# A change to a kernel

A Trainium2 kernel in raw Bass. Each change is traced through the code before it is run; then its result is given, and at the end why.

## The inputs

From the reference program:

~~~python
kernel_name = 'mk_conv_attn_hybrid_d4_conv_nchw1024_r4_160d8e'
~~~

The reference program's inputs, by name, type and shape:

~~~text
x: float32 [16, 256, 14, 14]
L0_conv_w1: float32 [64, 256, 1, 1]
L0_conv_b1: float32 [64]
L0_conv_g1: float32 [64]
L0_conv_be1: float32 [64]
L0_conv_w2: float32 [64, 64, 3, 3]
L0_conv_b2: float32 [64]
L0_conv_g2: float32 [64]
L0_conv_be2: float32 [64]
L0_conv_w3: float32 [256, 64, 1, 1]
L0_conv_b3: float32 [256]
L0_conv_g3: float32 [256]
L0_conv_be3: float32 [256]
L0_conv_residual_scale: float32 [1]
L1_conv_Wf: float32 [64, 256]
L1_conv_bf: float32 [64]
L1_conv_gf: float32 [64]
L1_conv_btf: float32 [64]
L1_conv_mf: float32 [64]
L1_conv_vf: float32 [64]
L1_conv_Wg: float32 [64, 256]
L1_conv_bg: float32 [64]
L1_conv_gg: float32 [64]
L1_conv_btg: float32 [64]
L1_conv_mg: float32 [64]
L1_conv_vg: float32 [64]
L1_conv_Wh: float32 [64, 256]
L1_conv_bh: float32 [64]
L1_conv_Wv: float32 [256, 64]
L1_conv_bv: float32 [256]
L2_attn_w_attn: float32 [256, 768]
L2_attn_b_attn: float32 [768]
L2_attn_w_proj: float32 [256, 256]
L2_attn_b_proj: float32 [256]
L2_ffn_norm_w: float32 [256]
L2_ffn_wq: float32 [256, 512]
L2_ffn_keys: float32 [8, 64, 2, 32]
L2_ffn_expert_down: float32 [4096, 256]
L2_ffn_expert_up: float32 [4096, 256]
L3_attn_Wq: float32 [256, 128]
L3_attn_Wk: float32 [256, 128]
L3_attn_Wv: float32 [256, 128]
L3_attn_Wout: float32 [128, 256]
L3_attn_bout: float32 [256]
L3_ffn_router_w: float32 [256, 8]
L3_ffn_w1: float32 [8, 256, 1024]
L3_ffn_b1: float32 [8, 1024]
L3_ffn_w2: float32 [8, 1024, 256]
L3_ffn_b2: float32 [8, 256]
~~~

## The kernel

This version passes the check below. Parts that the changes do not touch are left out, as marked.

~~~python
import concourse.bass as bass
from concourse import mybir
from contextlib import ExitStack
F32 = mybir.dt.float32
BF16 = mybir.dt.bfloat16
U32 = mybir.dt.uint32
ALU = mybir.AluOpType
ACT = mybir.ActivationFunctionType
LN_EXP = "natural_log_exp_and_others"
AX_X = mybir.AxisListType.X
LN_EPS, RMS_EPS = 1e-5, 1e-5
P = 128
B, C, HI, WI = 16, 256, 14, 14
HW = HI * WI
NT = B * HW
KC = C // P
TH = HW // 2
def wait(eng, semaphore, value):
    if isinstance(value, int) and value <= 0:
        return
    eng.wait_ge(semaphore, value)
def steps(eng, n, body):
    body(0)
    if n > 1:
        with eng.Fori(1, n) as i:
            body(i)
class Chain:
    def __init__(self, eng, semaphore):
        self.eng, self.sem = eng, semaphore
        self.base, self.k, self.start, self.per = 0, 0, 0, None
    def turn(self, n, units=1):
        if isinstance(n, int) and n == 0:
            self.start, self.k = self.k, 0
            self.base = self.start
        else:
# ... lines 36 to 38 left out
            self.base, self.k = self.start + n * (self.per // units), 0
# ... lines 40 to 42 left out
    def wait(self, but=0):
        self.eng.wait_ge(self.sem, self.base + self.k - but)
class Scope:
# ... lines 46 to 55 left out
    def sb(self, name, shape, dt=F32):
        return self.ctx.enter_context(self.nc.sbuf_tensor(f"{self.name}_{name}", shape, dt))
    def ps(self, name, shape=(P, 512), dt=F32):
        return self.ctx.enter_context(self.nc.psum_tensor(f"{self.name}_{name}_ps", list(shape), dt))
    def sem(self, name):
        s = self.nc.alloc_semaphore(f"{self.name}_{name}")
        self.sems.append(s)
        return s
# ... lines 64 to 67 left out
def constants(nc, S):
    ident = S.sb("ident", [P, P])
    mean_w = S.sb("mean_w", [P, P])
    filled, done = S.sem("filled"), S.sem("ident_done")
    with nc.Block() as block:
        @block.gpsimd
        def _(pool):
            nc.gpsimd.memset(ident[:, :], 0.0).then_inc(filled, 1)
            nc.gpsimd.memset(mean_w[:, :], 1.0 / C).then_inc(done, 1)
            pool.wait_ge(filled, 1)
            nc.gpsimd.affine_select(out=ident[:, :], in_=ident[:, :], compare_op=ALU.not_equal, fill=1.0,
                                    base=0, pattern=[[-1, P]], channel_multiplier=1).then_inc(done, 1)
            pool.wait_ge(done, 2)
    return ident, mean_w
def layer_norm(nc, name, x, xn, mean_w, eps, norm_w=None, rms_eps=None, copy_dram=None):
    N = 392
    var_scale = 1.0 if norm_w is None else 1.0 + rms_eps
    with Scope(nc, name) as S:
        eps_col = S.sb("eps", [P, 1])
        xs = [S.sb(f"xs{p}", [P, N]) for p in range(2)]
        sq = [S.sb(f"sq{p}", [P, KC, N]) for p in range(2)]
        ss = [S.sb(f"ss{p}", [P, N]) for p in range(2)]
        lnv = [S.sb(f"lnv{p}", [P, N]) for p in range(2)]
        rs = [S.sb(f"rs{p}", [P, N]) for p in range(2)]
        mean_ps = [S.ps(f"mean{p}") for p in range(2)]
        var_ps = [S.ps(f"var{p}") for p in range(2)]
        summed, mean_ready, centred, squared = S.sem("summed"), S.sem("mean_ready"), S.sem("centred"), S.sem("squared")
        sq_summed = S.sem("sq_summed")
        var_ready, ln_ready, rs_ready, normed = S.sem("var_ready"), S.sem("ln_ready"), S.sem("rs_ready"), S.sem("normed")
# ... lines 97 to 99 left out
        n_turns = NT // N // 2
        block = S.block()
        def tok(t, n):
            return t[:, :, bass.ds(n * N, N)] if not isinstance(n, int) else t[:, :, n * N:(n + 1) * N]
        @block.sync
        def _(sp):
# ... lines 106 to 108 left out
            if copy_dram is not None:
                def body(n):
                    sp.wait_ge(normed, n + 1)
                    sp.dma_start(copy_dram[:, :, bass.ds(n * N, N)].rearrange("k p t -> p k t"), tok(xn, n)).then_inc(stored, 16)
                steps(sp, NT // N, body)
                sp.wait_ge(stored, 16 * (NT // N))
        @block.tensor
        def _(pe):
            def mean(n, p):
                pe.wait_ge(summed, n + 1)
                wait(pe, centred, n - 1)
                nc.tensor.matmul(mean_ps[p][:, 0:N], mean_w[:, :], xs[p][:, :], start=True, stop=True).then_inc(mean_ready, 1)
            def variance(n, p):
                pe.wait_ge(sq_summed, n + 1)
                wait(pe, ln_ready, n - 1)
                nc.tensor.matmul(var_ps[p][:, 0:N], mean_w[:, :], ss[p][:, :], start=True, stop=True).then_inc(var_ready, 1)
            for p in range(2):
                mean(p, p)
            def body(i):
                for p in range(2):
                    variance(2 * i + p, p)
                    mean(2 * i + p + 2, p)
            steps(pe, n_turns - 1, body)
            for p in range(2):
                variance(NT // N - 2 + p, p)
        @block.scalar
        def _(act):
            act.preload_act_table_set(LN_EXP)
            def body(i):
# ... lines 138 to 142 left out
                for p in range(2):
                    n = 2 * i + p
                    act.wait_ge(consts, 1)
                    act.wait_ge(var_ready, n + 1)
                    nc.scalar.activation(lnv[p][:, :], var_ps[p][:, 0:N], ACT.Ln, scale=var_scale,
                                         bias=eps_col[:, 0:1]).then_inc(ln_ready, 1)
                    act.wait_ge(ln_ready, n + 1)
                    wait(act, normed, n - 1)
                    nc.scalar.activation(rs[p][:, :], lnv[p][:, :], ACT.Exp, scale=-0.5).then_inc(rs_ready, 1)
            steps(act, n_turns, body)
        @block.vector
        def _(dve):
            nc.vector.memset(eps_col[:, :], eps if norm_w is None else eps * rms_eps).then_inc(consts, 1)
            if norm_w is not None:
                dve.wait_ge(nw_loaded, 16)
            def add_halves(n, p):
                wait(dve, mean_ready, n - 1)
                xc = tok(x, n)
                nc.vector.tensor_tensor(xs[p][:, :], xc[:, 0, :], xc[:, 1, :], ALU.add).then_inc(summed, 1)
            def centre(n, p):
                dve.wait_ge(mean_ready, n + 1)
                nc.vector.tensor_tensor(tok(xn, n), tok(x, n), mean_ps[p][:, 0:N].unsqueeze(1).broadcast_to([P, KC, N]),
                                        ALU.subtract).then_inc(centred, 1)
            def add_squares(n, p):
                dve.wait_ge(squared, n + 1)
                wait(dve, var_ready, n - 1)
                nc.vector.tensor_tensor(ss[p][:, :], sq[p][:, 0, :], sq[p][:, 1, :], ALU.add).then_inc(sq_summed, 1)
            def scale(n, p):
                dve.wait_ge(rs_ready, n + 1)
                for k in range(KC):
                    xk = tok(xn, n)[:, k, :]
                    if norm_w is None:
                        ins = nc.vector.tensor_tensor(xk, xk, rs[p][:, :], ALU.mult)
                    else:
                        ins = nc.vector.scalar_tensor_tensor(xk, xk, nw[:, k:k + 1], rs[p][:, :], ALU.mult, ALU.mult)
                ins.then_inc(normed, 1)
            for p in range(2):
                add_halves(p, p)
            for p in range(2):
                centre(p, p)
            def body(i):
                for p in range(2):
                    n = 2 * i + p
                    add_halves(n + 2, p)
                    add_squares(n, p)
                for p in range(2):
                    n = 2 * i + p
                    centre(n + 2, p)
                    scale(n, p)
            steps(dve, n_turns - 1, body)
            for p in range(2):
                add_squares(NT // N - 2 + p, p)
            for p in range(2):
                scale(NT // N - 2 + p, p)
def l0_conv(nc, x_dram, w, x, ident):
# ... lines 198 to 365 stand in the diff
            def link(ins):
# ... lines 367 to 420 stand in the diff
    SCALE = MID ** -0.5
    with Scope(nc, "l1") as S:
        wn = S.sb("wn", [MID, 3, C])
        wvn = S.sb("wvn", [P, KC, MID])
        wt = S.sb("wt", [P, KC, 3, MID])
        wvt = S.sb("wvt", [MID, C])
        col = S.sb("col", [MID, 2, 5])
        bh = S.sb("bh", [MID, 1])
        bv = S.sb("bv", [P, KC])
        eps_col = S.sb("eps", [MID, 1])
        lnv, rstd = S.sb("lnv", [MID, 2]), S.sb("rstd", [MID, 2])
        scale, shift, tmp = S.sb("scale", [MID, 2]), S.sb("shift", [MID, 2]), S.sb("tmp", [MID, 2])
        xi = [S.sb(f"xi{p}", [P, KC, HW]) for p in range(2)]
        fg = [S.sb(f"fg{p}", [MID, 2, HW]) for p in range(2)]
        ht = [S.sb(f"ht{p}", [TH, 2, MID]) for p in range(2)]
        nm = [S.sb(f"nm{p}", [TH, 2]) for p in range(2)]
        ex = [S.sb(f"ex{p}", [TH, 2, HW]) for p in range(2)]
        total = [S.sb(f"total{p}", [TH, 2]) for p in range(2)]
        inv = [S.sb(f"inv{p}", [TH, 2]) for p in range(2)]
        pn = [S.sb(f"pn{p}", [TH, 2, HW]) for p in range(2)]
        pt = [S.sb(f"pt{p}", [TH, 2, HW]) for p in range(2)]
        z = [S.sb(f"z{p}", [MID, HW]) for p in range(2)]
        a_ps = [S.ps(f"a{p}") for p in range(2)]
        s_ps = [S.ps(f"s{p}") for p in range(2)]
        h_ps, pt_ps = S.ps("h"), [S.ps(f"pt{p}") for p in range(2)]
        z_ps = S.ps("z")
        w_in, consts, w_turned, w_ready = S.sem("w_in"), S.sem("consts"), S.sem("w_turned"), S.sem("w_ready")
        ln_ready, rstd_ready, aff_ready, link_s = S.sem("ln_ready"), S.sem("rstd_ready"), S.sem("aff_ready"), S.sem("link")
        xi_in = [S.sem(f"xi_in{p}") for p in range(2)]
        fg_done, h_done, fg_ready, h_ready = S.sem("fg_done"), S.sem("h_done"), S.sem("fg_ready"), S.sem("h_ready")
        s_done, max_done, exp_done, inv_done, pn_ready = S.sem("s_done"), S.sem("max_done"), S.sem("exp_done"), S.sem("inv_done"), S.sem("pn_ready")
        t_done, pt_ready, z_done, z_ready, o_done, x_done = S.sem("t_done"), S.sem("pt_ready"), S.sem("z_done"), S.sem("z_ready"), S.sem("o_done"), S.sem("x_done")
        N_W = 4 + 10 + 2
        block = S.block()
        def image(t, n):
            return t[:, :, bass.ds(n * HW, HW)]
        def pairs(eng, body):
            def both(i):
                for p in range(2):
                    body(2 * i + p, p)
            steps(eng, B // 2, both)
        def loop(eng, both):
            both(0, False)
            with eng.Fori(1, B // 2 - 1) as i:
                both(i, False)
            both(B // 2 - 1, True)
        @block.sync
        def _(sp):
            for j, v in enumerate(("Wf", "Wg", "Wh")):
                sp.dma_start(wn[:, j, :], w[v]).then_inc(w_in, 16)
            sp.dma_start(wvn[:, :, :], w["Wv"].rearrange("(k p) c -> p k c", p=P)).then_inc(w_in, 16)
            for j, s in enumerate("fg"):
                for n, v in enumerate(("b", "g", "bt", "m", "v")):
                    sp.dma_start(col[:, j, n:n + 1], w[v + s].rearrange("(p a) -> p a", a=1)).then_inc(w_in, 16)
            sp.dma_start(bh[:, :], w["bh"].rearrange("(p a) -> p a", a=1)).then_inc(w_in, 16)
            sp.dma_start(bv[:, :], w["bv"].rearrange("(k p) -> p k", p=P), allow_slow_non_contiguous=True).then_inc(w_in, 16)
# ... lines 477 to 481 left out
        def _(pool):
            nc.gpsimd.memset(eps_col[:, :], EPS).then_inc(consts, 1)
        @block.tensor
        def _(pe):
            pe.wait_ge(w_in, 16 * N_W)
            for j in range(3):
                for k in range(KC):
                    mm = nc.tensor.transpose(a_ps[0][:, (3 * k + j) * MID:(3 * k + j + 1) * MID], wn[:, j, k * P:(k + 1) * P], ident[0:MID, 0:MID])
            for k in range(KC):
                mm = nc.tensor.transpose(a_ps[1][0:MID, k * P:(k + 1) * P], wvn[:, k, :], ident[:, :])
            mm.then_inc(w_turned, 1)
            pe.wait_ge(w_ready, 1)
# ... lines 494 to 514 left out
            def turn(n, p):
                pe.wait_ge(pn_ready, n + 1)
                wait(pe, pt_ready, n - 1)
                for t in range(2):
                    for u in range(2):
                        mm = nc.tensor.transpose(pt_ps[p][0:TH, u * HW + t * TH:u * HW + (t + 1) * TH], pn[p][:, t, u * TH:(u + 1) * TH],
                                                 ident[0:TH, 0:TH])
# ... lines 522 to 545 left out
        def _(act):
            act.preload_act_table_set(LN_EXP)
            act.wait_ge(w_in, 16 * N_W)
            act.wait_ge(consts, 1)
            nc.scalar.activation(lnv[:, :], col[:, :, 4], ACT.Ln, bias=eps_col[:, 0:1]).then_inc(ln_ready, 1)
            act.wait_ge(ln_ready, 1)
            nc.scalar.activation(rstd[:, :], lnv[:, :], ACT.Exp, scale=-0.5).then_inc(rstd_ready, 1)
            act.wait_ge(aff_ready, 1)
            def inputs_out(n, p):
                act.wait_ge(fg_done, n + 1)
                wait(act, s_done, n - 1)
                for j in range(2):
                    ins = nc.scalar.activation(fg[p][:, j, :], a_ps[p][0:MID, j * HW:(j + 1) * HW], ACT.Relu,
                                               scale=scale[:, j:j + 1], bias=shift[:, j:j + 1])
                ins.then_inc(fg_ready, 1)
            def mixed_out(n, p):
                act.wait_ge(h_done, n - p + 2)
                wait(act, z_done, n - 1)
                nc.scalar.activation(ht[p][:, :, :], h_ps[0:TH, 2 * p * MID:(2 * p + 2) * MID].rearrange("q (t m) -> q t m", t=2),
                                     ACT.Copy).then_inc(h_ready, 1)
# ... lines 566 to 568 left out
            def both(i, last):
                for p in range(2):
# ... lines 571 to 573 left out
                    for t in range(2):
                        ins = nc.scalar.activation(ex[p][:, t, :], s_ps[p][0:TH, t * HW:(t + 1) * HW], ACT.Exp, scale=SCALE,
                                                   bias=nm[p][:, t:t + 1], accum_out=total[p][:, t:t + 1])
# ... lines 577 to 580 left out
                for p in range(2):
# ... lines 582 to 584 left out
                    nc.scalar.activation(pt[p][:, :, :], pt_ps[p][0:TH, 0:2 * HW].rearrange("p (u t) -> p u t", u=2), ACT.Copy).then_inc(pt_ready, 1)
                for p in range(2):
# ... lines 587 to 589 left out
                    nc.scalar.activation(z[p][:, :], z_ps[0:MID, 0:HW], ACT.Identity, bias=bh[:, 0:1]).then_inc(z_ready, 1)
# ... lines 591 to 595 left out
        def _(dve):
            dve.wait_ge(w_turned, 1)
            nc.vector.tensor_copy(wt[:, :, :, :], a_ps[0][:, 0:KC * 3 * MID].rearrange("p (k j m) -> p k j m", k=KC, j=3))
            nc.vector.tensor_copy(wvt[:, :], a_ps[1][0:MID, 0:C]).then_inc(w_ready, 1)
            dve.wait_ge(w_in, 16 * N_W)
            dve.wait_ge(rstd_ready, 1)
            nc.vector.tensor_tensor(scale[:, :], col[:, :, 1], rstd[:, :], ALU.mult).then_inc(link_s, 1)
            nc.vector.tensor_tensor(tmp[:, :], col[:, :, 0], col[:, :, 3], ALU.subtract).then_inc(link_s, 1)
            dve.wait_ge(link_s, 2)
            nc.vector.tensor_tensor(tmp[:, :], tmp[:, :], scale[:, :], ALU.mult).then_inc(link_s, 1)
            dve.wait_ge(link_s, 3)
            nc.vector.tensor_tensor(shift[:, :], tmp[:, :], col[:, :, 2], ALU.add).then_inc(aff_ready, 1)
            def both(i):
                for p in range(2):
# ... lines 610 to 613 left out
                    nc.vector.tensor_scalar(nm[p][:, :], inv[p][:, :], -SCALE, None, ALU.mult).then_inc(max_done, 1)
# ... lines 615 to 631 left out
def attention(nc, name, x, xn, ident, heads, causal, q_scale, out_scale, load_w, w_out, b_qkv, b_out):
    D = 16
# ... lines 634 to 636 left out
    HR = 32
# ... lines 638 to 644 left out
    rows = [(0, 0, 1), (1, 1, 2)] if causal else [(0, 0, 2), (1, 2, 2)]
    with Scope(nc, name) as S:
# ... lines 647 to 670 left out
        w_in, c_in, consts, masked = S.sem("w_in"), S.sem("c_in"), S.sem("consts"), S.sem("masked")
# ... lines 672 to 708 left out
        def _(sp):
            load_w(sp, w_qkv, w_in)
            sp.wait_ge(w_cleared, 1)
            for j in range(P // HR):
                sp.dma_start(w_o[j * HR:j * HR + D, :, :], w_out.rearrange("(g j d) c -> j d g c", j=P // HR, d=D)[j]).then_inc(w_in, 16)
# ... lines 714 to 719 left out
            def stack(n, p):
# ... lines 721 to 723 left out
                for s in range(2):
                    sp.wait_ge(dumped[s], 16 * (n + 1))
                    for g, pair in enumerate(PAIRS):
                        for m in range(MT):
                            sp.dma_start(stacks[p][s][g * D:(g + 1) * D, m * GH:(m + 1) * GH, :],
                                         pieces_dram[s][pair[s], :, m, :].rearrange("(h d) t -> d h t", d=D)).then_inc(stacked[s], 16)
# ... lines 730 to 743 left out
        def _(pool):
# ... lines 745 to 748 left out
            nc.gpsimd.tensor_copy(ident_b[:, :], ident[0:TH, 0:TH]).then_inc(consts, 1)
# ... lines 750 to 752 left out
            nc.gpsimd.affine_select(out=pick_sum[:, :], in_=pick_sum[:, :], compare_op=ALU.not_equal, fill=1.0,
                                    base=-D, pattern=[[-HR, P // HR], [0, HR]], channel_multiplier=1).then_inc(consts, 1)
            nc.gpsimd.affine_select(out=mask_b[:, :, :], in_=mask_b[:, :, :], compare_op=ALU.is_ge, fill=1e30,
                                    base=0, pattern=[[0, 2], [-1, TH]], channel_multiplier=1).then_inc(consts, 1)
        @block.tensor
        def _(pe):
# ... lines 759 to 824 left out
            pe.wait_ge(w_in, 16 * (n_w + P // HR))
# ... lines 826 to 858 left out
            pe.wait_ge(x_done, B - 1)
# ... lines 860 to 863 left out
        def _(act):
            act.preload_act_table_set(LN_EXP)
            def projected(n, s):
                act.wait_ge((q_done, k_done)[s], n + 1)
                wait(act, cut[s], n)
                scale = (-q_scale, 1.0)[s]
                for m in range(MT):
                    if b_qkv is not None:
                        ins = nc.scalar.activation(full[s][:, m, :], io_ps[:, m * HW:(m + 1) * HW], ACT.Identity, scale=scale,
                                                   bias=(bq, bk)[s][:, m:m + 1])
# ... lines 874 to 883 left out
            def outputs_out(n, p, b):
                act.wait_ge(pv_done, n * heads + 8 * (b + 1))
                wait(act, proj_done, n)
                nc.scalar.activation(o[:, b, :], out_bank(p, b)[:, 0:2 * HW], ACT.Copy).then_inc(o_out, 1)
            def log_sums(n, b):
                act.wait_ge(spread, OB * n + b + 1)
                wait(act, rinv_ready, n)
                nc.scalar.activation(lns[:, b, :], io_ps[:, 0:2 * HW], ACT.Ln).then_inc(ln_done, 1)
            def inverse_sums(n):
                act.wait_ge(ln_done, OB * (n + 1))
                wait(act, o_ready, n)
                nc.scalar.activation(rinv[:, :, :], lns[:, :, :], ACT.Exp, scale=-1.0).then_inc(rinv_ready, 1)
            def turned_out(n, h):
                act.wait_ge(t_done, n * heads + h + 1)
                wait(act, pv_done, n * heads + h - 3)
                nc.scalar.activation(pt[h % 4][:, :], pt_ps[h % 2][0:TH, 0:SW], ACT.Copy).then_inc(pt_ready[h % 2], 1)
# ... lines 900 to 938 left out
        def _(dve):
            chain = Chain(dve, own)
            def cut_up(n, s):
# ... lines 942 to 949 left out
                last = nc.vector.tensor_tensor(pieces[s][:, 2, :, :], rest[:, :, :], pieces[s][:, 1, :, :], ALU.subtract)
# ... lines 951 to 963 left out
            def normalize(n):
                dve.wait_ge(rinv_ready, n + 1)
                nc.vector.scalar_tensor_tensor(o[:, :, :], o[:, :, :], out_scale, rinv[:, :, :], ALU.mult, ALU.mult).then_inc(o_ready, 1)
# ... lines 967 to 973 left out
            if b_qkv is not None:
                nc.vector.tensor_scalar(bq[:, :], bq[:, :], -q_scale, None, ALU.mult).then_inc(bias_scaled, 1)
# ... lines 976 to 998 left out
def l2_weights(w_attn):
    def load(sp, w_qkv, w_in):
        if sp is None:
            return 1
        sp.dma_start(w_qkv[:, :, :], w_attn.rearrange("(k p) n -> p k n", p=P)).then_inc(w_in, 16)
# ... lines 1004 to 1012 left out
def peer_ffn(nc, x, xn_dram, w, ident):
    NH, NK, DK, TOP = 8, 64, 32, 16
# ... lines 1015 to 1017 left out
    NTILE = 2
# ... lines 1019 to 1021 left out
    J = 32
# ... lines 1023 to 1029 left out
    with Scope(nc, "peer") as S:
# ... lines 1031 to 1061 left out
        w_in, d_in, w_turned = S.sem("w_in"), S.sem("d_in"), S.sem("w_turned")
# ... lines 1063 to 1070 left out
        pad = S.sb("pad", [1, 1 + NTILE])
        block = S.block()
        NPAIR = J // 2
# ... lines 1074 to 1108 left out
        def _(pool):
# ... lines 1110 to 1116 left out
            def chunk(n, p, last):
                for hb in range(LATE, NHB):
                    for q in range(4):
                        pool.wait_ge(m_copied, 4 * (NHB - LATE) * n + 4 * (hb - LATE) + q + 1)
                        ts = slice(hb * HT + q * GT, hb * HT + (q + 1) * GT)
                        nc.gpsimd.tensor_tensor(g[:, :, ts], g[:, :, ts], m_copy[q % 2].rearrange("p (t j) -> p j t", j=J),
                                                ALU.mult).then_inc(g_done_late, 1)
            chunks(pool, chunk)
        @block.tensor
        def _(pe):
# ... lines 1127 to 1206 left out
            def chunk(n, p, last):
                hidden(n, p, range(EARLY))
                for t in range(NTILE):
                    turn(n, t)
                hidden(n, p, range(EARLY, NPAIR))
                if not last:
                    queries(n + 1, 1 - p)
                for hb in range(NHB):
                    scatter(n, hb)
                    if hb < NTILE and not last:
                        scores(n + 1, hb)
                experts_out(n)
            chunks(pe, chunk)
        @block.scalar
        def _(act):
# ... lines 1222 to 1244 left out
            def chunk(n, p, last):
                wait(act, out_done, n)
                hidden_out(n, range(EARLY))
                for t in range(NTILE):
                    act.wait_ge(tr_done, NTILE * n + t + 1)
                    ts = slice(t * TT, (t + 1) * TT)
                    if t == 0:
                        wait(act, oh_ready, NHB * n)
                    nc.scalar.activation(wh_t[:, ts], tr_ps[:, 2 * TT:3 * TT], ACT.Copy)
                    nc.scalar.activation(a_t[:, ts], tr_ps[:, 0:TT], ACT.Copy)
                    nc.scalar.activation(b_t[:, ts], tr_ps[:, TT:2 * TT], ACT.Copy).then_inc(tr_ready, 1)
                hidden_out(n, range(EARLY, NPAIR))
                if not last:
                    query_out(n + 1)
                    for t in range(NTILE):
                        score_out(n + 1, t)
                for k in range(4 * (NHB - LATE)):
                    act.wait_ge(m_done, 4 * NHB * n + 4 * LATE + k + 1)
                    wait(act, g_done_late, 4 * (NHB - LATE) * n + k - 1)
                    nc.scalar.activation(m_copy[k % 2], x_ps[k % 4][:, 0:GT * J], ACT.Copy).then_inc(m_copied, 1)
            chunks(act, chunk)
        @block.vector
        def _(dve):
            dve.wait_ge(w_turned, 1)
            dve.wait_ge(iota_done, TOP + 3)
            for q in range(4):
                rows = slice(32 * q, 32 * q + 32)
# ... lines 1272 to 1322 left out
            def make_codes(n):
# ... lines 1324 to 1390 left out
                row, column = (codes[:, c, :].rearrange("t (h k) -> t k h", k=TOP) for c in range(2))
# ... lines 1392 to 1424 left out
            def chunk(n, p, last):
                if p == 0:
                    chain.turn(n, 2)
                low_weights(n, 0)
                one_hots(n, 0)
                low_weights(n, 1)
                for hb in range(NHB - 1):
                    one_hots(n, hb + 1)
                    if hb < LATE:
                        weigh(n, hb)
                if not last:
                    for t in range(NTILE):
                        top_halves(n + 1, t)
                    make_codes(n + 1)
                dve.wait_ge(out_done, n + 1)
                xs = x[:, :, bass.ds(n * CT, CT)]
                nc.vector.tensor_tensor(xs, xs, out_ps[:, 0:KC * CT].rearrange("p (k t) -> p k t", k=KC), ALU.add).then_inc(x_done, 1)
            chunks(dve, chunk)
def moe_ffn(nc, x, xn, y_dram, w, ident):
    E, F = 8, 1024
    CAP = NT // E
    TT = 112
    NTILES = NT // TT
    Q = 4
    QT = Q * TT
    KF = F // P
    ST = CAP // 4
    IMGS = 4
    with Scope(nc, "moe") as S:
# ... lines 1454 to 1458 left out
        logits, rows = S.sb("logits", [TT, NTILES, E]), S.sb("rows", [TT, NTILES, C])
# ... lines 1460 to 1466 left out
        before = [S.sb(f"before{p}", [TT, NTILES, E]) for p in range(2)]
# ... lines 1468 to 1470 left out
        w1 = [S.sb(f"w1_{p}", [P, KC, F]) for p in range(2)]
        w2 = [S.sb(f"w2_{p}", [P, KF, C]) for p in range(2)]
        b1_rows, b1, b2 = S.sb("b1_rows", [E * KF, P]), S.sb("b1", [P, E * KF]), S.sb("b2", [ST, E, C])
# ... lines 1474 to 1482 left out
        w_in = [S.sem(f"w_in{p}") for p in range(2)]
# ... lines 1484 to 1538 left out
        def _(pool):
# ... lines 1540 to 1546 left out
            nc.gpsimd.affine_select(out=tri[:, :], in_=ones[:, :], compare_op=ALU.is_ge, fill=0.0,
                                    base=0, pattern=[[1, TT]], channel_multiplier=-1).then_inc(consts, 1)
# ... lines 1549 to 1653 left out
        def _(dve):
# ... lines 1655 to 1685 left out
            d, src = 1, 0
            while d < NTILES:
# ... lines 1688 to 1691 left out
                d, src = 2 * d, 1 - src
# ... lines 1693 to 1748 left out
def network(nc, w, y_dram):
    with Scope(nc, "net") as S:
        ident, mean_w = constants(nc, S)
# ... lines 1752 to 1788 left out
~~~

## The check

Each version is built for the chip and then run in the instruction-level simulator with its race detector on. The run must end, and the outputs must be finite and agree with the reference within bounds. A version can fail by a data race, a semaphore race, a deadlock, NaN or inf, wrong values, a read of memory that it has not written, or a refusal by the build. The simulator fills memory that was never written with NaN and refuses most reads of bytes that still belong to an earlier tile.

## Change 1, to the kernel above

~~~diff
--- before.py
+++ after.py
@@ -198,168 +198,186 @@
     MID = 64
     IPC = 2
     NCH = B // IPC
+    NPAIR = NCH // 2
     N = IPC * HW
-    PW = WI + 2
+    RW = WI + 1
+    IMG = (HI + 2) * RW
+    NW = HI * RW
     EPS = 1e-5
-    N_COL = 16
+    N_COL = 18
+    ORDER = [c + NPAIR * h for c in range(NPAIR) for h in range(2)]
+    TILES = [(c, k, h) for c in range(NPAIR) for k in range(KC) for h in range(2)]
+    HELD = 8
     with Scope(nc, "l0") as S:
-        w1n, w3n = S.sb("w1n", [MID, C]), S.sb("w3n", [P, KC, MID])
+        w1n = S.sb("w1n", [MID, C])
+        w3n = S.sb("w3n", [P, KC, 2, MID])
         w2n = S.sb("w2n", [MID, 9 * MID])
         w2r = S.sb("w2r", [MID, 9, MID])
         w1t = S.sb("w1t", [P, KC, P])
-        w2t = S.sb("w2t", [P, 3, P])
-        w2s = S.sb("w2s", [MID, 3, P])
-        w3t = S.sb("w3t", [MID, C])
+        w2t = S.sb("w2t", [P, 3, MID])
+        w2s = S.sb("w2s", [P, 3, MID])
+        w3t = S.sb("w3t", [P, C])
+        half_sum = S.sb("half_sum", [P, P])
         bias1, gam1, bet1 = S.sb("b1", [P, 1]), S.sb("g1", [P, 1]), S.sb("be1", [P, 1])
         bias2, gam2, bet2 = S.sb("b2", [P, 1]), S.sb("g2", [P, 1]), S.sb("be2", [P, 1])
         bias3, gam3, bet3 = S.sb("b3", [P, KC]), S.sb("g3", [P, KC]), S.sb("be3", [P, KC])
         rsc = S.sb("rsc", [P, 5])
         eps_col = S.sb("eps", [P, 1])
-        y1 = S.sb("y1", [P, NT])
-        ypad = S.sb("ypad", [P, B, PW, PW])
-        y2 = S.sb("y2", [MID, NT])
-        y3 = S.sb("y3", [P, KC, NT])
-        stats = S.sb("stats", [P, 4, NCH, 6])
+        ypad = S.sb("ypad", [P, B * IMG + 64])
+        lin = [S.sb(f"lin{p}", [P, N]) for p in range(2)]
+        y2 = S.sb("y2", [P, NPAIR, N])
+        y3 = S.sb("y3", [P, len(TILES), N])
+        stats = S.sb("stats", [P, NCH, 6])
+        stats2 = S.sb("stats2", [P, NPAIR, 6])
+        stats3 = S.sb("stats3", [P, KC, NCH, 6])
         mv = S.sb("mv", [P, 4, 2])
+        half_mv = S.sb("half_mv", [P, 2])
+        dev = S.sb("dev", [P, 1])
         lnv, rstd = S.sb("lnv", [P, 4]), S.sb("rstd", [P, 4])
-        scale, shift, mscale = S.sb("scale", [P, 4]), S.sb("shift", [P, 4]), S.sb("mscale", [P, 4])
+        scale, shift, off = S.sb("scale", [P, 4]), S.sb("shift", [P, 4]), S.sb("off", [P, 4])
         scale3, shift3 = S.sb("scale3", [P, KC]), S.sb("shift3", [P, KC])
-        wps = [S.ps(f"w{p}") for p in range(2)]
-        cps = [S.ps(f"c{p}") for p in range(4)]
+        cps = [S.ps(f"c{p}") for p in range(8)]
         col_in = S.sem("col_in")
-        w_in, x_in = S.sem("w_in"), [S.sem(f"x_in{c}") for c in range(NCH)]
-        w_turned, w_ready, cleared = S.sem("w_turned"), S.sem("w_ready"), S.sem("cleared")
+        w_in, x_in = [S.sem(f"w_in{j}") for j in range(3)], [S.sem(f"x_in{c}") for c in range(NCH)]
+        w1_turned, w3_turned, w2_turned, w2_ordered = S.sem("w1_turned"), S.sem("w3_turned"), S.sem("w2_turned"), S.sem("w2_ordered")
+        w1_ready, w3_ready, w2_ready = S.sem("w1_ready"), S.sem("w3_ready"), S.sem("w2_ready")
+        cleared, half_made = S.sem("cleared"), S.sem("half_made")
         conv1_done, conv2_done, conv3_done = S.sem("conv1_done"), S.sem("conv2_done"), S.sem("conv3_done")
-        y1_ready, y2_ready, y3_ready = S.sem("y1_ready"), S.sem("y2_ready"), S.sem("y3_ready")
         var_ready, ln_ready, rstd_ready, aff_ready = S.sem("var_ready"), S.sem("ln_ready"), S.sem("rstd_ready"), S.sem("aff_ready")
-        padded, act2_done, sum_done, res_done = S.sem("padded"), S.sem("act2_done"), S.sem("sum_done"), S.sem("res_done")
-        soft_in, w2_ordered, dve_link = S.sem("soft_in"), S.sem("w2_ordered"), S.sem("dve_link")
+        padded_low, padded_high, act2_done = S.sem("padded_low"), S.sem("padded_high"), S.sem("act2_done")
+        stats3_done, y3_out, sum_done, res_done = S.sem("stats3_done"), S.sem("y3_out"), S.sem("sum_done"), S.sem("res_done")
+        soft_in, dve_link, half_in, halved = S.sem("soft_in"), S.sem("dve_link"), S.sem("half_in"), S.sem("halved")
         block = S.block()
-        HALF = [slice(0, MID), slice(MID, P)]
-        def chunk(t, c):
-            return t[:, bass.ds(c * N, N)]
+        LOW, HIGH = slice(0, MID), slice(MID, P)
+        def bank3(i):
+            return cps[(i + 4) % 8]
+        def x_tile(i):
+            c, k, h = TILES[i]
+            at = (NPAIR * h + c) * N
+            return x[:, k, at:at + N]
+        def padded_rows(c):
+            return ypad[:, c * IPC * IMG:(c + 1) * IPC * IMG].rearrange("p (b r w) -> p b r w", b=IPC, w=RW)
+        def window(c, at):
+            return ypad[:, c * IPC * IMG + at:(c + 1) * IPC * IMG + at].rearrange("p (b r) -> p b r", b=IPC)[:, :, 0:NW]
+        def load_x(eng, k):
+            for c in ORDER:
+                eng.dma_start(x[:, k, c * N:(c + 1) * N].rearrange("p (b t) -> p b t", b=IPC),
+                              x_dram[c * IPC:(c + 1) * IPC, k * P:(k + 1) * P].rearrange("b p t -> p b t")).then_inc(x_in[c], 16)
         @block.sync
         def _(sp):
-            sp.dma_start(w1n[:, :], w["w1"].rearrange("o c h w -> o (c h w)")).then_inc(w_in, 16)
-            sp.dma_start(w2n[:, :], w["w2"].rearrange("o i h w -> o (i h w)")).then_inc(w_in, 16)
-            sp.dma_start(w3n[:, :, :], w["w3"].rearrange("(k o) c h w -> o k (c h w)", k=KC)).then_inc(w_in, 16)
-            for c in range(NCH):
-                for k in range(KC):
-                    sp.dma_start(x[:, k, c * N:(c + 1) * N].rearrange("p (b t) -> p b t", b=IPC),
-                                 x_dram[c * IPC:(c + 1) * IPC, k * P:(k + 1) * P].rearrange("b p t -> p b t")).then_inc(x_in[c], 16)
+            sp.dma_start(w1n[:, :], w["w1"].rearrange("o c h w -> o (c h w)")).then_inc(w_in[0], 16)
+            load_x(sp, 0)
+            sp.dma_start(w2n[:, :], w["w2"].rearrange("o i h w -> o (i h w)")).then_inc(w_in[1], 16)
+            for d in range(2):
+                sp.dma_start(w3n[:, :, d, :], w["w3"].rearrange("(k o) c h w -> o k (c h w)", k=KC)).then_inc(w_in[2], 16)
         @block.gpsimd
         def _(pool):
+            nc.gpsimd.memset(half_sum[:, :], 0.0).then_inc(half_in, 1)
+            nc.gpsimd.memset(eps_col[:, :], EPS).then_inc(cleared, 1)
+            nc.gpsimd.memset(w2s[:, :, :], 0.0).then_inc(cleared, 1)
+            nc.gpsimd.memset(ypad[:, :], 0.0).then_inc(cleared, 1)
+            for d in (0, MID, -MID):
+                pool.wait_ge(half_in, {0: 1, MID: 2, -MID: 3}[d])
+                nc.gpsimd.affine_select(out=half_sum[:, :], in_=half_sum[:, :], compare_op=ALU.not_equal, fill=0.5,
+                                        base=d, pattern=[[-1, P]], channel_multiplier=1).then_inc(half_in, 1)
             def column(dst, src):
                 pool.dma_start(dst, src.rearrange("(p a) -> p a", a=1)).then_inc(col_in, 16)
-            for dst, v in ((bias1, "b1"), (gam1, "g1"), (bet1, "be1")):
-                for h in HALF:
+            for dst, v in ((bias1, "b1"), (gam1, "g1"), (bet1, "be1"), (bias2, "b2"), (gam2, "g2"), (bet2, "be2")):
+                for h in (LOW, HIGH):
                     column(dst[h, 0:1], w[v])
-            for dst, v in ((bias2, "b2"), (gam2, "g2"), (bet2, "be2")):
-                column(dst[0:MID, 0:1], w[v])
             for dst, v in ((bias3, "b3"), (gam3, "g3"), (bet3, "be3")):
                 for k in range(KC):
                     column(dst[:, k:k + 1], w[v][k * P:(k + 1) * P])
             pool.dma_start(rsc[:, 0:1], w["residual_scale"].partition_broadcast(P)).then_inc(col_in, 16)
-            nc.gpsimd.memset(eps_col[:, :], EPS).then_inc(cleared, 1)
-            nc.gpsimd.memset(ypad[:, :, :, :], 0.0).then_inc(cleared, 1)
         @block.tensor
         def _(pe):
-            pe.wait_ge(w_in, 16 * 3)
+            pe.wait_ge(w_in[0], 16)
             for k in range(KC):
-                for h in range(2):
-                    nc.tensor.transpose(wps[0][:, (2 * k + h) * MID:(2 * k + h + 1) * MID], w1n[:, k * P:(k + 1) * P],
-                                        ident[0:MID, 0:MID])
-            for k in range(KC):
-                mm = nc.tensor.transpose(wps[0][0:MID, 256 + k * P:256 + (k + 1) * P], w3n[:, k, :], ident[:, :])
-            mm.then_inc(w_turned, 1)
-            pe.wait_ge(w2_ordered, 1)
-            for ky in range(3):
-                nc.tensor.transpose(wps[1][:, ky * MID:(ky + 1) * MID], w2r[:, 3 * ky:3 * ky + 2, :].rearrange("o t i -> o (t i)"), ident[0:MID, 0:MID])
-            for ky in range(3):
-                mm = nc.tensor.transpose(wps[1][0:MID, (3 + ky) * MID:(4 + ky) * MID], w2r[:, 3 * ky + 2, :], ident[0:MID, 0:MID])
-            mm.then_inc(w_turned, 1)
-            pe.wait_ge(w_ready, 1)
-            for c in range(NCH):
+                mm = nc.tensor.transpose(cps[7][:, k * MID:(k + 1) * MID], w1n[:, k * P:(k + 1) * P], ident[0:MID, 0:MID])
+            mm.then_inc(w1_turned, 1)
+            pe.wait_ge(w1_ready, 1)
+            for j, c in enumerate(ORDER):
+                if j == NCH - 1:
+                    pe.wait_ge(w3_ready, 1)
+                    pe.wait_ge(w2_ready, 1)
                 pe.wait_ge(x_in[c], 32)
-                wait(pe, y1_ready, c - 3)
                 for k in range(KC):
-                    mm = nc.tensor.matmul(cps[c % 4][:, 0:N], w1t[:, k, :], x[:, k, c * N:(c + 1) * N],
-                                          start=(k == 0), stop=(k == KC - 1))
+                    mm = nc.tensor.matmul(cps[c][:, 0:N], w1t[:, k, :], x[:, k, c * N:(c + 1) * N], start=(k == 0), stop=(k == KC - 1))
                 mm.then_inc(conv1_done, 1)
-            pe.wait_ge(w_ready, 2)
-            pe.wait_ge(y1_ready, NCH)
-            def conv2(i):
-                for p in range(2):
-                    c = 2 * i + p
-                    pe.wait_ge(padded, c + 1)
-                    wait(pe, y2_ready, c - 1)
-                    src = ypad[:, bass.ds(c * IPC, IPC), :, :]
-                    out = cps[p][:, 0:N].rearrange("o (b h w) -> o b h w", b=IPC, h=HI)
+                if j == 3:
+                    pe.wait_ge(w_in[1], 16)
+                    pe.wait_ge(w2_ordered, 1)
                     for ky in range(3):
-                        nc.tensor.matmul(out, w2t[:, ky, :], src[:, :, ky:ky + HI, 0:WI], start=(ky == 0), stop=False)
-                        mm = nc.tensor.matmul(out, w2s[:, ky, :], src[0:MID, :, ky:ky + HI, 2:2 + WI], start=False, stop=(ky == 2))
-                    mm.then_inc(conv2_done, 1)
-            steps(pe, NCH // 2, conv2)
-            pe.wait_ge(y2_ready, NCH)
-            def conv3(i):
-                for p in range(2):
-                    c = 2 * i + p
-                    pe.wait_ge(act2_done, c + 1)
-                    wait(pe, y3_ready, 2 * c - 2)
+                        nc.tensor.transpose(cps[7][:, ky * MID:(ky + 1) * MID], w2r[:, 3 * ky:3 * ky + 2, :].rearrange("o t i -> o (t i)"),
+                                            ident[0:MID, 0:MID])
+                    for ky in range(3):
+                        mm = nc.tensor.transpose(cps[7][0:MID, (3 + ky) * MID:(4 + ky) * MID], w2r[:, 3 * ky + 2, :], ident[0:MID, 0:MID])
+                    mm.then_inc(w2_turned, 1)
+                if j == 5:
+                    pe.wait_ge(w_in[2], 32)
+                    pe.wait_ge(w2_ready, 1)
                     for k in range(KC):
-                        nc.tensor.matmul(cps[2 * p + k][:, 0:N], w3t[:, k * P:(k + 1) * P], chunk(y2, c),
-                                         start=True, stop=True).then_inc(conv3_done, 1)
-            steps(pe, NCH // 2, conv3)
+                        mm = nc.tensor.transpose(cps[7][:, k * P:(k + 1) * P], w3n[:, k, :, :].rearrange("o d i -> o (d i)"), ident[:, :])
+                    mm.then_inc(w3_turned, 1)
+            for c in range(NPAIR):
+                pe.wait_ge(padded_low, 2 * c + 2)
+                pe.wait_ge(padded_high, 2 * c + 2)
+                for j in range(6):
+                    ky, pair = j % 3, j < 3
+                    for h, rows in enumerate((LOW, HIGH)):
+                        out = cps[c][rows, 0:IPC * NW].rearrange("o (b r) -> o b r", b=IPC)
+                        mm = nc.tensor.matmul(out, (w2t if pair else w2s)[:, ky, :], window(c + NPAIR * h, ky * RW + (0 if pair else 2)),
+                                              start=(j == 0), stop=(j == 5))
+                mm.then_inc(conv2_done, 1)
+            pe.wait_ge(half_in, 4)
+            pe.wait_ge(var_ready, 2)
+            nc.tensor.matmul(cps[4][:, 0:2], half_sum[:, :], half_mv[:, :], start=True, stop=True).then_inc(halved, 1)
+            for i, (c, k, h) in enumerate(TILES):
+                pe.wait_ge(act2_done, c + 1)
+                if i == 0:
+                    pe.wait_ge(var_ready, 3)
+                if 4 <= i < 8:
+                    pe.wait_ge(act2_done, i - 3)
+                if i >= 8:
+                    pe.wait_ge(stats3_done, i - 7)
+                    pe.wait_ge(y3_out, i - 7)
+                rows = (LOW, HIGH)[h]
+                nc.tensor.matmul(bank3(i)[:, 0:N], w3t[rows, k * P:(k + 1) * P], y2[rows, c, :], start=True, stop=True).then_inc(conv3_done, 1)
         @block.scalar
         def _(act):
             act.preload_act_table_set(LN_EXP)
-            act.wait_ge(col_in, 16 * N_COL)
-            act.wait_ge(cleared, 2)
+            load_x(act, 1)
+            act.wait_ge(cleared, 3)
+            def rstd_of(n, s, var_at):
+                act.wait_ge(var_ready, var_at)
+                nc.scalar.activation(lnv[:, s], mv[:, s, 1], ACT.Ln, bias=eps_col[:, 0:1]).then_inc(ln_ready, 1)
+                act.wait_ge(ln_ready, n + 1)
+                nc.scalar.activation(rstd[:, s], lnv[:, s], ACT.Exp, scale=-0.5).then_inc(rstd_ready, 1)
+                act.wait_ge(aff_ready, n + 1)
+            rstd_of(0, slice(0, 1), 1)
+            for j, c in enumerate(ORDER):
+                dst = padded_rows(c)[LOW, :, 1:1 + HI, 1:1 + WI]
+                nc.scalar.activation(dst, cps[c][LOW, 0:N].rearrange("p (b h w) -> p b h w", b=IPC, h=HI),
+                                     ACT.Relu, scale=scale[LOW, 0:1], bias=shift[LOW, 0:1]).then_inc(padded_low, 1)
+            act.wait_ge(col_in, 16 * N_COL + 16)
             nc.scalar.activation(rsc[:, 1:2], rsc[:, 0:1], ACT.Abs).then_inc(soft_in, 1)
             act.wait_ge(soft_in, 1)
             nc.scalar.activation(rsc[:, 2:3], rsc[:, 1:2], ACT.Exp, scale=-1.0).then_inc(soft_in, 1)
             act.wait_ge(soft_in, 2)
             nc.scalar.activation(rsc[:, 3:4], rsc[:, 2:3], ACT.Ln, bias=1.0).then_inc(soft_in, 1)
-            for c in range(NCH):
-                act.wait_ge(conv1_done, c + 1)
-                nc.scalar.activation(y1[:, c * N:(c + 1) * N], cps[c % 4][:, 0:N], ACT.Identity, bias=bias1[:, 0:1]).then_inc(y1_ready, 1)
-            def rstd_of(n, s, h):
-                act.wait_ge(var_ready, n + 1)
-                nc.scalar.activation(lnv[0:h, s], mv[0:h, s, 1], ACT.Ln, bias=eps_col[0:h, 0:1]).then_inc(ln_ready, 1)
-                act.wait_ge(ln_ready, n + 1)
-                nc.scalar.activation(rstd[0:h, s], lnv[0:h, s], ACT.Exp, scale=-0.5).then_inc(rstd_ready, 1)
-                act.wait_ge(aff_ready, n + 1)
-            rstd_of(0, slice(0, 1), P)
-            def pad(c):
-                for h, off in ((0, 1), (1, 0)):
-                    dst = ypad[HALF[h], bass.ds(c * IPC, IPC), 1:1 + HI, off:off + WI]
-                    ins = nc.scalar.activation(dst, chunk(y1, c)[HALF[h], :].rearrange("p (b h w) -> p b h w", b=IPC, h=HI),
-                                               ACT.Relu, scale=scale[HALF[h], 0:1], bias=shift[HALF[h], 0:1])
-                ins.then_inc(padded, 1)
-            steps(act, NCH, pad)
-            def out2(i):
-                for p in range(2):
-                    c = 2 * i + p
-                    act.wait_ge(conv2_done, c + 1)
-                    nc.scalar.activation(chunk(y2, c), cps[p][0:MID, 0:N], ACT.Identity, bias=bias2[0:MID, 0:1]).then_inc(y2_ready, 1)
-            steps(act, NCH // 2, out2)
-            rstd_of(1, slice(1, 2), MID)
-            def relu2(c):
-                nc.scalar.activation(chunk(y2, c), chunk(y2, c), ACT.Relu, scale=scale[0:MID, 1:2], bias=shift[0:MID, 1:2]).then_inc(act2_done, 1)
-            steps(act, NCH, relu2)
-            def out3(i):
-                for p in range(2):
-                    c = 2 * i + p
-                    for k in range(KC):
-                        act.wait_ge(conv3_done, 2 * c + k + 1)
-                        nc.scalar.activation(chunk(y3[:, k, :], c), cps[2 * p + k][:, 0:N], ACT.Identity, bias=bias3[:, k:k + 1]).then_inc(y3_ready, 1)
-            steps(act, NCH // 2, out3)
-            rstd_of(2, slice(2, 4), P)
-            def relu3(c):
-                act.wait_ge(sum_done, c + 1)
-                for k in range(KC):
-                    nc.scalar.activation(chunk(x[:, k, :], c), chunk(y3[:, k, :], c), ACT.Relu, bias=shift3[:, k:k + 1]).then_inc(res_done, 1)
-            steps(act, NCH, relu3)
+            rstd_of(1, slice(1, 2), 3)
+            for c in range(NPAIR):
+                nc.scalar.activation(y2[:, c, :].rearrange("p (r w) -> p r w", w=WI),
+                                     cps[c][:, 0:IPC * NW].rearrange("p (r w) -> p r w", w=RW)[:, :, 0:WI],
+                                     ACT.Relu, scale=scale[:, 1:2], bias=shift[:, 1:2]).then_inc(act2_done, 1)
+            for i in range(HELD):
+                act.wait_ge(conv3_done, i + 1)
+                nc.scalar.activation(y3[:, i, :], bank3(i)[:, 0:N], ACT.Copy).then_inc(y3_out, 1)
+            rstd_of(2, slice(2, 4), 4)
+            for i, (c, k, h) in enumerate(TILES):
+                act.wait_ge(sum_done, i + 1)
+                nc.scalar.activation(x_tile(i), y3[:, i, :], ACT.Relu, bias=shift3[:, k:k + 1]).then_inc(res_done, 1)
+            act.wait_ge(res_done, len(TILES))
         @block.vector
         def _(dve):
             links = [0]
@@ -367,54 +385,75 @@
                 links[0] += 1
                 ins.then_inc(dve_link, 1)
                 dve.wait_ge(dve_link, links[0])
-            dve.wait_ge(w_in, 16 * 3)
-            dve.wait_ge(col_in, 16 * N_COL)
+            dve.wait_ge(w1_turned, 1)
+            nc.vector.tensor_copy(w1t[:, :, :].rearrange("p k (d m) -> p k d m", d=2),
+                                  cps[7][:, 0:KC * MID].rearrange("p (k m) -> p k m", k=KC).unsqueeze(2).broadcast_to([P, KC, 2, MID])).then_inc(w1_ready, 1)
+            dve.wait_ge(w_in[1], 16)
             nc.vector.tensor_copy(w2r[:, :, :], w2n[:, :].rearrange("o (i t) -> o t i", t=9)).then_inc(w2_ordered, 1)
-            dve.wait_ge(w_turned, 1)
-            nc.vector.tensor_copy(w1t[:, :, :], wps[0][:, 0:256].rearrange("p (k m) -> p k m", k=KC))
-            nc.vector.tensor_copy(w3t[:, :], wps[0][0:MID, 256:512]).then_inc(w_ready, 1)
-            dve.wait_ge(w_turned, 2)
-            for h in HALF:
-                nc.vector.tensor_copy(w2t[:, :, h], wps[1][:, 0:3 * MID].rearrange("p (y m) -> p y m", y=3))
-                ins = nc.vector.tensor_copy(w2s[:, :, h], wps[1][0:MID, 3 * MID:6 * MID].rearrange("p (y m) -> p y m", y=3))
-            ins.then_inc(w_ready, 1)
-            def affine(n, s, h, g, b):
+            def centre(s, b, mean):
+                link(nc.vector.tensor_tensor(off[:, s], mean, b[:, :], ALU.add))
+                link(nc.vector.tensor_tensor(off[:, s], b[:, :], off[:, s], ALU.subtract))
+            def affine(n, s, g, b):
                 dve.wait_ge(rstd_ready, n + 1)
-                link(nc.vector.tensor_tensor(scale[0:h, s], g[0:h, :], rstd[0:h, s], ALU.mult))
-                link(nc.vector.tensor_tensor(mscale[0:h, s], mv[0:h, s, 0], scale[0:h, s], ALU.mult))
-                return nc.vector.tensor_tensor(shift[0:h, s], b[0:h, :], mscale[0:h, s], ALU.subtract)
-            for c in range(NCH):
-                dve.wait_ge(y1_ready, c + 1)
-                ins = nc.vector.bn_stats(stats[:, 0, c, :], y1[:, c * N:(c + 1) * N])
+                link(nc.vector.tensor_tensor(scale[:, s], g[:, :], rstd[:, s], ALU.mult))
+                link(nc.vector.tensor_tensor(shift[:, s], off[:, s], scale[:, s], ALU.mult))
+                return nc.vector.tensor_tensor(shift[:, s], b[:, :], shift[:, s], ALU.add)
+            for j, c in enumerate(ORDER):
+                dve.wait_ge(conv1_done, j + 1)
+                ins = nc.vector.bn_stats(stats[:, c, :], cps[c][:, 0:N])
+                if j == 4:
+                    dve.wait_ge(w2_turned, 1)
+                    dve.wait_ge(cleared, 2)
+                    nc.vector.tensor_copy(w2t[:, :, :], cps[7][:, 0:3 * MID].rearrange("p (y m) -> p y m", y=3))
+                    nc.vector.tensor_copy(w2s[LOW, :, :], cps[7][LOW, 3 * MID:6 * MID].rearrange("p (y m) -> p y m", y=3)).then_inc(w2_ready, 1)
+                if j == 5:
+                    dve.wait_ge(w3_turned, 1)
+                    nc.vector.tensor_copy(w3t[:, :], cps[7][:, 0:C]).then_inc(w3_ready, 1)
             link(ins)
-            nc.vector.bn_aggr(mv[:, 0, :], stats[:, 0, :, :]).then_inc(var_ready, 1)
-            affine(0, slice(0, 1), P, gam1, bet1).then_inc(aff_ready, 1)
-            for c in range(NCH):
-                dve.wait_ge(y2_ready, c + 1)
-                ins = nc.vector.bn_stats(stats[0:MID, 1, c, :], y2[:, c * N:(c + 1) * N])
+            link(nc.vector.bn_aggr(mv[:, 0, :], stats[:, :, :]))
+            nc.vector.memset(dev[:, :], 0.0).then_inc(var_ready, 1)
+            dve.wait_ge(col_in, 16 * N_COL + 16)
+            centre(slice(0, 1), bias1, mv[:, 0:1, 0])
+            affine(0, slice(0, 1), gam1, bet1).then_inc(aff_ready, 1)
+            dve.wait_ge(aff_ready, 1)
+            dve.wait_ge(cleared, 3)
+            for j, c in enumerate(ORDER):
+                p = j % 2
+                link(nc.vector.tensor_scalar(lin[p][HIGH, :], cps[c][HIGH, 0:N], scale[HIGH, 0:1], shift[HIGH, 0:1], ALU.mult, ALU.add))
+                nc.vector.tensor_scalar(padded_rows(c)[HIGH, :, 1:1 + HI, 0:WI], lin[p][HIGH, :].rearrange("p (b h w) -> p b h w", b=IPC, h=HI),
+                                        0.0, None, ALU.max).then_inc(padded_high, 1)
+            for c in range(NPAIR):
+                dve.wait_ge(conv2_done, c + 1)
+                ins = nc.vector.bn_stats(stats2[:, c, :], cps[c][:, 0:IPC * NW].rearrange("p (r w) -> p r w", w=RW)[:, :, 0:WI])
             link(ins)
-            nc.vector.bn_aggr(mv[0:MID, 1, :], stats[0:MID, 1, :, :]).then_inc(var_ready, 1)
-            affine(1, slice(1, 2), MID, gam2, bet2).then_inc(aff_ready, 1)
-            for c in range(NCH):
-                for k in range(KC):
-                    dve.wait_ge(y3_ready, 2 * c + k + 1)
-                    ins = nc.vector.bn_stats(stats[:, 2 + k, c, :], y3[:, k, c * N:(c + 1) * N])
-            link(ins)
+            nc.vector.bn_aggr(half_mv[:, :], stats2[:, :, :]).then_inc(var_ready, 1)
+            dve.wait_ge(var_ready, 2)
+            dve.wait_ge(halved, 1)
+            link(nc.vector.tensor_copy(mv[:, 1, :], cps[4][:, 0:2]))
+            link(nc.vector.tensor_tensor(dev[:, :], half_mv[:, 0:1], mv[:, 1, 0:1], ALU.subtract))
+            link(nc.vector.tensor_tensor(dev[:, :], dev[:, :], dev[:, :], ALU.mult))
+            nc.vector.tensor_tensor(mv[:, 1, 1:2], mv[:, 1, 1:2], dev[:, :], ALU.add).then_inc(var_ready, 1)
+            centre(slice(1, 2), bias2, mv[:, 1:2, 0])
+            affine(1, slice(1, 2), gam2, bet2).then_inc(aff_ready, 1)
+            for i, (c, k, h) in enumerate(TILES):
+                dve.wait_ge(conv3_done, i + 1)
+                ins = nc.vector.bn_stats(stats3[:, k, NPAIR * h + c, :], bank3(i)[:, 0:N])
+                ins.then_inc(stats3_done, 1)
+            dve.wait_ge(stats3_done, len(TILES))
             for k in range(KC):
-                ins = nc.vector.bn_aggr(mv[:, 2 + k, :], stats[:, 2 + k, :, :])
+                ins = nc.vector.bn_aggr(mv[:, 2 + k, :], stats3[:, k, :, :])
             ins.then_inc(var_ready, 1)
-            link(affine(2, slice(2, 4), P, gam3, bet3))
+            dve.wait_ge(var_ready, 4)
+            centre(slice(2, 4), bias3, mv[:, 2:4, 0])
+            link(affine(2, slice(2, 4), gam3, bet3))
             dve.wait_ge(soft_in, 3)
             link(nc.vector.scalar_tensor_tensor(rsc[:, 4:5], rsc[:, 0:1], 0.0, rsc[:, 3:4], ALU.max, ALU.add))
             nc.vector.tensor_scalar(scale3[:, :], scale[:, 2:4], rsc[:, 4:5], None, ALU.mult)
             nc.vector.tensor_scalar(shift3[:, :], shift[:, 2:4], rsc[:, 4:5], None, ALU.mult).then_inc(aff_ready, 1)
             dve.wait_ge(aff_ready, 3)
-            def residual(c):
-                for k in range(KC):
-                    ins = nc.vector.scalar_tensor_tensor(chunk(y3[:, k, :], c), chunk(y3[:, k, :], c), scale3[:, k:k + 1],
-                                                         chunk(x[:, k, :], c), ALU.mult, ALU.add)
-                ins.then_inc(sum_done, 1)
-            steps(dve, NCH, residual)
+            for i, (c, k, h) in enumerate(TILES):
+                src = y3[:, i, :] if i < HELD else bank3(i)[:, 0:N]
+                nc.vector.scalar_tensor_tensor(y3[:, i, :], src, scale3[:, k:k + 1], x_tile(i), ALU.mult, ALU.add).then_inc(sum_done, 1)
 def l1_attention(nc, x, w, ident):
     MID = 64
     EPS = 1e-5
~~~

### Trace

Step 1. Hunks of `l0_conv`.
- Constants: NCH=8, NPAIR=4, RW=15, IMG=240, NW=210. `ORDER`=0,4,1,5,2,6,3,7. `TILES` has 16 entries in (c,k,h) order.
- Buffers: `y1` goes; `lin`, `half_sum`, `half_mv`, `dev`, `off`, `stats2`, `stats3` come; `y2`, `y3`, `ypad` are reshaped. PSUM becomes `cps[0..7]`.
- Semaphores: `w_in` splits in three; the w1/w2/w3 chains, `padded_low/high`, `stats3_done`, `y3_out`, `half_in`, `halved` are new.
- sync and scalar share the x loads. gpsimd builds `half_sum`, and columns load twice.
- PE, ACT and DVE bodies are rewritten: conv1 stays in PSUM, conv2 uses column halves, conv3 uses row halves.

Step 2. Space. PSUM is 8 banks of 2 KiB; l1 also declares 2+2+1+2+1 = 8, so an outer tensor holding a bank would already break l1. In SBUF, `ypad` is 15.6 KB against 16.4, `y3` is the same size, `y2` falls to 6.3 KB, `y1` goes and `lin` adds 3.1 KB. The total shrinks.

Step 3. Loads. Columns: 6 vectors × 2 halves + 3×2 = 18, plus `rsc`: 19 DMAs, and the waits ask `16 * N_COL + 16` = 304. `x_in[c]` gets 16 from each of two queues and is awaited at its full 32. `w_in[2]` gets 32, awaited at 32. No partial count is used.

Step 4. `cps[7]` is used four times by the end of conv1. The w1 transposes increment `w1_turned`; DVE copies and gives `w1_ready`. After j=3, PE has `w1_ready`, waits `w_in[1]` and `w2_ordered`, and writes w2. DVE at j=4 needs `conv1_done` 5 and `w2_turned`, then gives `w2_ready`. PE after j=5 waits `w2_ready` and writes w3; DVE at j=5 needs `conv1_done` 6 and `w3_turned`. PE at j=7 (c=7) waits `w3_ready`. No cycle appears, and each overwrite follows its read.

Step 5. Are both halves of the weights filled? `w1t` receives the 64 columns twice through the broadcast. `w2t` rows 0-63 hold kx=0 and rows 64-127 kx=1. `w2s[HIGH]` is the Pool memset; the LOW copy follows `cleared` 2, the increments being eps, w2s, ypad in FIFO order. `w3n[:, k, :, :]` is 128 wide, so its transpose gives both halves of `w3t`. All are written before reading.

Step 6. Padding geometry. LOW data lie at columns 1..14 of 15, HIGH at 0..13. Tap kx=2 at w=13 falls on the next row's column 0, zero. The last window ends at 3840+32, within 3904. For c=0 the largest element used is 240+32+209 = 481, in row 0 of chunk 1, which holds only memset data since pads write rows 1..14. ACT and DVE both wait `cleared` 3. PE waits both `padded` counts at 2c+2, which covers chunks c and c+4.

Step 7. conv2 accumulation. Two groups are open in one bank, with `start` at j=0 for each half. Do they clear one another's bits? The Trainium skill's PSUM page puts the zero region at bank × written quadrants; outputs at partitions 0-63 and 64-127 are disjoint. Width 420 fits one bank. The fifteenth column is finite and is dropped by `[:, :, 0:WI]`.

Step 8. First statistics. `link(ins)` waits on the last `bn_stats`, and `bn_aggr` is linked before the `dev` memset gives `var_ready` 1. `off` = b − (mean + b) = −mean, correct for a conv left without its bias. `off` and `shift` in place are each linked. ACT waits `aff_ready` 1, and DVE waits it too before padding. `lin[p]` is linked before its read and alternates.

Step 9. Second statistics. `half_in` passes 1,2,3,4; the selects put 0.5 where j=p, j=p+64, j=p−64. PE waits 4 and `var_ready` 2. Its output bank `cps[4]` was released by `padded_low/high` 8. `mv[:,1]` is the average, and dev² is added to the average variance: right for equal counts. ACT's `rstd_of(1, ..., 3)` waits the finished variance. `bn_stats` now takes a 28×14 strided view; 392 elements match the earlier count. The Trainium skill does not say more of that operand's form.

Step 10. conv3 banks. i=0 → `cps[4]`, after `var_ready` 3, which follows the linked copy out of it. i=1..3 → 5..7, free since padding. i=4..7 → 0..3, waiting `act2_done` 1..4. i=8 → `cps[4]`, waiting `stats3_done` 1 and `y3_out` 1; i=15 → `cps[3]`, waiting 8 and 8. ACT makes exactly 8 copies, so there is no hang. Row tiles alternate, but consecutive matmuls use different banks, and reuse of a bank is ordered.

Step 11. Two engines on one bank. ACT and DVE padding read different halves of `cps[c]`, hence different quadrants. For tiles 0..7, however, ACT's `act.wait_ge(conv3_done, i + 1)` with the Copy of `bank3(i)` and DVE's same wait with `bn_stats(... bank3(i))` are unordered, over the same bank and partitions. Both only read. The same PSUM page says that read against read also collides on the chip. As a memory race the pair carries no write; each against PE's writes is closed by `conv3_done` before and by `stats3_done`/`y3_out` after. Whether the check counts read-read as a bank conflict cannot be settled from the printed lines. This stays as the main risk.

Step 12. Final part. `stats3_done` 16 precedes `bn_aggr`; `var_ready` 4 precedes `centre`. DVE reads `y3[:, i, :]` for i<8 after `conv3_done` 16, and tile 15's matmul waited `y3_out` 8, so the ACT writes are ordered. For i≥8 the source is PSUM with x in SBUF: one PSUM tensor, legal. Tiles 8..15 sit in eight distinct banks that nobody rewrites. ACT waits `sum_done` i+1 before writing `x_tile(i)`. `x_tile` at (4h+c)·392 matches y2's halves. `soft_in` 3 comes from ACT before it needs `aff_ready` 2: no cycle.

Step 13. Weighing. Values, counts, bounds and the wait graph close. The riskiest access is the simultaneous read of `bank3(i)` by ACT and DVE. With no write in the pair, and all writes fenced by `pe.wait_ge(stats3_done, i - 7)` and `pe.wait_ge(y3_out, i - 7)`, a pass is the likelier forecast; a reported bank conflict is the alternative.

Verdict before the run: it passes the check (chance of passing: 66 in 100).

### Result

The version failed with a data race.

~~~text
PsumBankConflict: PSUM bank conflict (core 0): Activation READ(l0_c4_ps) and the earlier DVE READ(l0_c4_ps) both use PSUM bank 4, partitions 0-31, and nothing orders them: the earlier instruction is DVE instruction #51 and engine Activation is only synchronized with DVE instructions through #50.
Prior Instruction I-472 : DVE BNStats wait:S[l0_conv3_done]>=1 out=[dt.float32@l0_stats3_set:[[96, 128], [1, 6]]] in=[dt.float32@l0_c4_ps_set:[[512, 128], [1, 392]]]  update:S[l0_stats3_done]++1
Current Instruction I-320 : ACT Activation wait:S[l0_conv3_done]>=1 out=[dt.float32@l0_y3_set:[[6272, 128], [1, 392]]] in=[dt.float32@l0_c4_ps_set:[[512, 128], [1, 392]], 0, 1, 0] func=ActivationFunctionType.Copy  update:S[l0_y3_out]++1
~~~

## Trying a fix

Step 11 found this pair: I-320, ACT's `Copy`, and I-472, DVE's `bn_stats`, both read `l0_c4_ps` in bank 4 on `conv3_done` 1. A repair must order ACT behind DVE; `stats3_done` already counts these reads, so waiting on it at `i + 1` suffices.

~~~diff
--- before.py
+++ after.py
@@ -372,5 +372,5 @@
                                      ACT.Relu, scale=scale[:, 1:2], bias=shift[:, 1:2]).then_inc(act2_done, 1)
             for i in range(HELD):
-                act.wait_ge(conv3_done, i + 1)
+                act.wait_ge(stats3_done, i + 1)
                 nc.scalar.activation(y3[:, i, :], bank3(i)[:, 0:N], ACT.Copy).then_inc(y3_out, 1)
             rstd_of(2, slice(2, 4), 4)
~~~

For all eight held tiles the ACT copy follows DVE's read, and that read follows the matmul through `conv3_done`. DVE never waits for `y3_out` before its read, and PE needs a copy only from tile 8 on, so no cycle arises. Conv1 and conv2 reads are separated by `aff_ready` or by quadrants. The remaining risk is a fault in the final part, which the first run may not have reached. Chance of passing: 88 in 100.

The patched version passed the check.

The patched version passed, so the order closes the conflict for all eight held tiles; it was not run on a chip. The patch cures the fault and gives up only the overlap of the two reads of one tile. "A repair must order ACT behind DVE" is too strong: the reverse order would also do. "DVE never waits for `y3_out`" holds for the held tiles; from tile 8 it waits through PE.

## Why change 1 failed

The deciding rule is on the Trainium skill's PSUM page: two engines on one bank and quadrant collide, reads against reads included. The old code kept to it: ACT alone read the conv3 banks, and DVE's `bn_stats` read `y3` in SBUF after `y3_ready`.

A chip is exposed to harm: the page reports that overlapping ScalarE and VectorE reads of one bank and quadrant raised the collision error on 20 of 20 executes, and that colliding readers mostly get wrong data. This kernel itself was not run on a chip.

The trace in hindsight. The forecast was wrong. Step 11 found the exact pair and cited the read-read rule, then declared that the checker's view "cannot be settled". The check as printed names data races and does not say whether a bank conflict between two reads counts as one. The page, however, says reads against reads are included, so a missing write was no ground for expecting a pass.

Step 13 repeated the error with "no write in the pair", and rested on `pe.wait_ge(stats3_done, i - 7)` and `pe.wait_ge(y3_out, i - 7)`. Those fence PE's later write to the bank and do not order ACT against DVE. Setting the two waits for i=0 side by side, with no `stats3_done` wait on ACT and no `y3_out` wait on DVE, shows the fault before any run. The patched version supplies the first of these.

Step 11's contrast with padding was right: there ACT reads `LOW` and DVE `HIGH`, different quadrants.

To carry over. When a change lets two engines access PSUM, as here where ScalarE and VectorE both read a matmul result, require an ordering between the two accesses, reads included, wherever they share a bank and quadrant. Waits on the matmul alone release both at once, and the lack of a write does not make the pair safe.
